# A change to a kernel

A Trainium2 kernel in Tile. Each change is traced through the code before it is run; then its result is given, and at the end why.

## The inputs

The reference program's inputs, by name, type and shape:

~~~text
x: float32 [16, 128, 256]
ctx_2048: float32 [16, 128, 256]
L0_attn_Wq: float32 [256, 2048]
L0_attn_bq: float32 [2048]
L0_attn_Wcmp: float32 [256, 1]
L0_attn_bcmp: float32 [1]
L0_attn_Wk: float32 [256, 128]
L0_attn_bk: float32 [128]
L0_attn_Wv: float32 [256, 128]
L0_attn_bv: float32 [128]
L0_attn_Wlk: float32 [256, 2048]
L0_attn_blk: float32 [2048]
L0_attn_Wlv: float32 [256, 2048]
L0_attn_blv: float32 [2048]
L0_attn_qn_w: float32 [128]
L0_attn_kn_w: float32 [128]
L0_attn_Wo: float32 [2048, 256]
L0_attn_bo: float32 [256]
L0_xattn_Wq: float32 [256, 256]
L0_xattn_bq: float32 [256]
L0_xattn_Wkv: float32 [256, 512]
L0_xattn_bkv: float32 [512]
L0_xattn_Wp: float32 [256, 256]
L0_xattn_bp: float32 [256]
L0_ffn_w_gate_up: float32 [2048, 256]
L0_ffn_w_down: float32 [256, 1024]
L1_attn_Wq: float32 [256, 256]
L1_attn_Wk: float32 [256, 256]
L1_attn_Wv: float32 [256, 256]
L1_attn_Wo: float32 [256, 256]
L1_xattn_context_lens: int32 [1]
L1_xattn_Wq: float32 [256, 256]
L1_xattn_bq: float32 [256]
L1_xattn_gq: float32 [256]
L1_xattn_Wk: float32 [256, 256]
L1_xattn_bk: float32 [256]
L1_xattn_gk: float32 [256]
L1_xattn_Wv: float32 [256, 256]
L1_xattn_bv: float32 [256]
L1_xattn_Wk_img: float32 [256, 256]
L1_xattn_bk_img: float32 [256]
L1_xattn_gk_img: float32 [256]
L1_xattn_Wv_img: float32 [256, 256]
L1_xattn_bv_img: float32 [256]
L1_xattn_Wo: float32 [256, 256]
L1_xattn_bo: float32 [256]
L1_ffn_gate_w: float32 [16, 256]
L1_ffn_w1: float32 [16, 352, 256]
L1_ffn_w2: float32 [16, 256, 176]
L1_ffn_shared_w1: float32 [704, 256]
L1_ffn_shared_w2: float32 [256, 352]
~~~

## The kernel

This version passes the check below. Parts that the changes do not touch are left out, as marked.

~~~python
import math
from contextlib import ExitStack
import numpy as np
import concourse.bass as bass
import concourse.tile as tile
from concourse import mybir
from concourse._compat import with_exitstack
from concourse.masks import make_identity
F32 = mybir.dt.float32
BF16 = mybir.dt.bfloat16
U8 = mybir.dt.uint8
U16 = mybir.dt.uint16
AF = mybir.ActivationFunctionType
ALU = mybir.AluOpType
AX = mybir.AxisListType
PSUM = bass.MemoryType.PSUM
P = 128
HID = 256
NB = 16
NT = NB * P
NG = 4
G = 512
NEG = -1e30
ROUND = 12582912.0
def bc(ap, axis, n):
    a = ap.unsqueeze(axis)
    shape = list(a.shape)
    shape[axis] = n
    return a.to_broadcast(shape)
@with_exitstack
def decoder(ctx: ExitStack, tc: tile.TileContext, w: dict, out: bass.AP):
    nc = tc.nc
    const = ctx.enter_context(tc.tile_pool(name="const", bufs=1))
    stat = ctx.enter_context(tc.tile_pool(name="stat", bufs=4))
    def exp_tables():
        nc.scalar.preload_act_table_set("natural_log_exp_and_others")
    exp_tables()
    xT = [const.tile([P, 2, G], F32, name=f"xT{g}") for g in range(NG)]
    xs = [const.tile([P, HID], F32, name=f"x{t}") for t in range(NB)]
# ... lines 40 to 42 left out
    ctxT_dram = w["ctxT"].rearrange("(k p) n -> p k n", p=P)
    def xTt(t, k):
        return xT[t // 4][:, k, (t % 4) * P : (t % 4 + 1) * P]
    ident = const.tile([P, P], F32, name="ident")
    make_identity(nc, ident)
    ident16 = const.tile([P, P], BF16, name="ident16")
    nc.vector.tensor_copy(ident16, ident)
    eps5 = const.tile([P, 1], F32, name="eps5")
    nc.gpsimd.memset(eps5, 1e-5)
    eps6 = const.tile([P, 1], F32, name="eps6")
    nc.gpsimd.memset(eps6, 1e-6)
    def load_w(pool, name, engine=None):
        ap = w[name]
        k, n = ap.shape[0] // P, ap.shape[1]
        t = pool.tile([P, k, n], F32, name=f"w_{name}")
        (engine or nc.sync).dma_start(out=t, in_=ap.rearrange("(k p) n -> p k n", p=P))
        return t
    def load_row(pool, ap, name, tag=None, bufs=None):
        n = ap.shape[0]
        kw = {} if tag is None else {"tag": tag, "bufs": bufs}
        t = pool.tile([P, n], F32, name=name, **kw)
        nc.gpsimd.dma_start(out=t, in_=ap.partition_broadcast(P))
        return t
    def rsqrt(dst, src, scale, eps):
        nc.scalar.activation(dst, src, AF.Ln, bias=eps, scale=scale)
        nc.scalar.activation(dst, dst, AF.Exp, scale=-0.5)
    def norm(g, last=False):
        mv = stat.tile([P, 4, 2], F32, tag="ln_mv", name="ln_mv")
        for i in range(4):
            st = stat.tile([P, 6], F32, tag="ln_st", name="ln_st")
            nc.vector.bn_stats(out=st, in_=xs[4 * g + i])
            nc.vector.bn_aggr(out=mv[:, i, :], in_=st)
        rstd = stat.tile([P, 4], F32, tag="ln_rstd", name="ln_rstd")
        rsqrt(rstd, mv[:, :, 1], 1.0, eps5)
        for i in range(4):
            t = 4 * g + i
            nc.vector.tensor_scalar(
                xs[t], xs[t], mv[:, i, 0:1], rstd[:, i : i + 1], ALU.subtract, ALU.mult
            )
            if last:
                nc.sync.dma_start(out=out[t * P : (t + 1) * P, :], in_=xs[t])
    def norm_T(g, k, psum, tag):
        pt = psum.tile([P, 4, P], F32, tag=tag, name="ln_pt")
        for i in range(4):
            nc.tensor.transpose(pt[:, i, :], xs[4 * g + i][:, k * P : (k + 1) * P], ident)
        nc.scalar.copy(xT[g][:, k, :], pt.rearrange("p a b -> p (a b)"))
    def layernorm(g, psum, tag, last=False):
        norm(g, last)
        if not last:
            for k in range(2):
                norm_T(g, k, psum, tag)
    def split3(a, parts):
        for n, part in enumerate(parts):
            nc.vector.tensor_copy(part, a)
            if n < 2:
                nc.vector.tensor_tensor(a, a, part, ALU.subtract)
    NH, D = 16, 128
    NC4 = P // 4
    NK = NC4 + P
    with ExitStack() as ph:
        pool = ph.enter_context(tc.tile_pool(name="l0a", bufs=1))
        wk = ph.enter_context(tc.tile_pool(name="l0a_k", bufs=2))
        ps = ph.enter_context(tc.tile_pool(name="l0a_ps", bufs=2, space=PSUM))
        wcmp = pool.tile([P, 2, 1], F32, name="wcmp")
        nc.sync.dma_start(out=wcmp, in_=w["L0_attn_Wcmp"].rearrange("(k p) n -> p k n", p=P))
        rope_t = pool.tile([P, 4, 32], F32, name="rope_t")
# ... lines 109 to 114 left out
        wts, bias = {}, {}
        for hg in range(4):
            cols = slice(hg * G, (hg + 1) * G)
            for nm in ("Wlk", "Wq", "Wlv"):
                t = wts[nm, hg] = pool.tile([P, 2, G], F32, name=f"{nm}_{hg}")
# ... lines 120 to 127 left out
            t = wts["Wo", hg] = pool.tile([P, 4, HID], F32, name=f"Wo_{hg}")
            nc.sync.dma_start(out=t, in_=w["L0_attn_Wo"][cols, :].rearrange("(h p) n -> p h n", p=P))
        blv = pool.tile([P, NH], F32, name="blv")
# ... lines 131 to 134 left out
        mask = pool.tile([P, 2, NK], BF16, name="mask")
# ... lines 136 to 147 left out
        gains = pool.tile([P, 64], F32, name="gains")
        nc.vector.tensor_tensor(gains, qn[:, 64:128], kn[:, 64:128], ALU.mult)
        def rope_tables(gain, at, scale, name):
            a = pool.tile([P, 2, 32], F32, name=f"{name}_a")
            b = pool.tile([P, 2, 32], F32, name=f"{name}_b")
            cos, sin = rope_t[:, at, :], rope_t[:, at + 1, :]
            for o, s, wt, k in (
                (a[:, 0, :], cos, gain[:, 0:32], scale),
                (a[:, 1, :], sin, gain[:, 0:32], scale),
                (b[:, 0, :], sin, gain[:, 32:64], -scale),
                (b[:, 1, :], cos, gain[:, 32:64], scale),
            ):
                nc.vector.scalar_tensor_tensor(o, s, k, wt, ALU.mult, ALU.mult)
            return a, b
# ... lines 162 to 165 left out
        def rope(dst, y, tables):
            a, b = tables
            nh = y.shape[1]
            ta = wk.tile([P, 4, 2, 32], F32, tag="rope_a", name="rope_a")
            tb = wk.tile([P, 4, 2, 32], F32, tag="rope_b", name="rope_b")
# ... lines 171 to 179 left out
        entT = pool.tile([P, 2, NB * NC4], F32, name="entT")
        ckT = pool.tile([P, NB * NC4], F32, name="ckT")
        wcmp_b = pool.tile([P, 2, P], F32, name="wcmp_b")
        nc.vector.tensor_copy(wcmp_b, wcmp.to_broadcast([P, 2, P]))
        cvz = [pool.tile([P, 4, D], F32, name=f"cvz{n}") for n in range(3)]
        for t in cvz:
            nc.gpsimd.memset(t, 0.0)
        def entries(g):
            pl = ps.tile([P, NC4 * 4, 4], F32, tag="proj", name="pl")
# ... lines 189 to 192 left out
            lg = wk.tile([P, P, 4], F32, tag="big0", name="lg", bufs=1)
            nc.vector.tensor_scalar(lg, pl, bcmp, None, ALU.add)
            mx = wk.tile([P, P], F32, tag="mx0", name="mx0", bufs=1)
# ... lines 196 to 201 left out
            for k in range(2):
                we = wk.tile([P, P, 4], F32, tag="big1", name="we", bufs=1)
                nc.gpsimd.tensor_tensor(we, lg, xT[g][:, k, :].rearrange("p (c r) -> p c r", r=4), ALU.mult)
                nc.vector.tensor_reduce(entT[:, k, g * P : (g + 1) * P], we, AX.X, ALU.add)
        def entry_keys(g):
            pk = ps.tile([P, D], F32, tag="proj", name="pk")
# ... lines 208 to 211 left out
            ck = wk.tile([P, 1, D], F32, tag="ck", name="ck", bufs=1)
            nc.vector.tensor_tensor(ck[:, 0, :], pk, bk_c, ALU.add)
            sq = wk.tile([P, D], F32, tag="cksq", name="cksq", bufs=1)
            ss = stat.tile([P, 1], F32, tag="ckss", name="ckss")
            nc.scalar.activation(sq, ck[:, 0, :], AF.Square, accum_out=ss)
            rs = stat.tile([P, 1], F32, tag="ckrs", name="ckrs")
# ... lines 218 to 222 left out
        def entry_keysT(g, ck):
            pt = ps.tile([P, P], F32, tag="tp", name="pt0")
            nc.tensor.transpose(pt, ck[:, 0, :], ident)
            nc.scalar.copy(ckT[:, g * P : (g + 1) * P], pt)
        def entry_values(b):
            pv = ps.tile([P, D], F32, tag="tp", name="pv0")
            for k in range(2):
                ent = wk.tile([P, 4, NC4], F32, tag="ent", name="ent")
                nc.gpsimd.tensor_copy(ent, bc(entT[:, k, b * NC4 : (b + 1) * NC4], 1, 4))
                nc.tensor.matmul(
                    pv, lhsT=ent.rearrange("p a b -> p (a b)"), rhs=wv_c[:, k, :], start=k == 0, stop=k == 1
                )
            for h in range(4):
                r = slice(NC4 * h, NC4 * h + NC4)
                nc.vector.tensor_tensor(cvz[b % 3][r, h, :], pv[r], bv_c[r], ALU.add)
        def project(b, hg, nm):
            pp = ps.tile([P, 4, D], F32, tag="proj", name="proj")
            for k in range(2):
                nc.tensor.matmul(
                    pp.rearrange("p h d -> p (h d)"), lhsT=xTt(b, k), rhs=wts[nm, hg][:, k, :], start=k == 0, stop=k == 1
                )
            return pp
        def normed(b, hg, st, nm, bn, n):
            pp = project(b, hg, nm)
            t = st[nm] = wk.tile([P, 4, D], F32, tag=f"raw_{nm}", name=f"raw_{nm}")
            nc.vector.tensor_tensor(t, pp, bias[bn, hg].rearrange("p (h d) -> p h d", h=4), ALU.add)
            sq = wk.tile([P, 4, D], F32, tag="sq", name="sq")
            nc.scalar.activation(sq, t, AF.Square)
            nc.vector.tensor_reduce(st["ss"][:, n, :], sq, AX.X, ALU.add)
            rope(t, t, (rope_k, rope_q)[n])
            if n == 0:
                nc.gpsimd.tensor_tensor(t[:, :, 64:128], t[:, :, 64:128], bc(gains, 1, 4), ALU.mult)
        def norms(st):
            rs = st["rs"] = stat.tile([P, 2, 4], F32, tag="rms_rs", name="rms_rs")
            rsqrt(rs, st["ss"], 1.0 / D, eps6)
            nc.gpsimd.tensor_tensor(st["Wlk"], st["Wlk"], bc(rs[:, 0, :], 2, D), ALU.mult)
        def values(b, hg, st):
            pp = project(b, hg, "Wlv")
            t = st["Wlv"] = wk.tile([P, 4, D], F32, tag="raw_Wlv", name="raw_Wlv", bufs=3)
            nc.scalar.copy(t, pp)
        def transposed(b, st):
            kT = st["kT"] = wk.tile([P, 4, NK], F32, tag="kT", name="kT")
            nc.gpsimd.tensor_copy(kT[:, :, 0:NC4], bc(ckT[:, b * NC4 : (b + 1) * NC4], 1, 4))
            qT = st["qT"] = wk.tile([P, 4, P], F32, tag="qT", name="qT")
            for nm, dst in (("Wlk", kT[:, :, NC4:NK]), ("Wq", qT)):
                pt = ps.tile([P, 4, P], F32, tag="tp", name="tp_qk")
                for h in range(4):
                    nc.tensor.transpose(pt[:, h, :], st[nm][:, h, :], ident)
                nc.scalar.copy(dst, pt)
        def scores(st):
            sc = ps.tile([P, 2, G], F32, tag="sc", name="sc", bufs=1)
# ... lines 274 to 288 left out
            cs = wk.tile([P, 4, NC4], F32, tag="csc", name="csc")
# ... lines 290 to 292 left out
            nm = stat.tile([P, 4], F32, tag="lm", name="lm")
# ... lines 294 to 297 left out
            sums = stat.tile([P, 2, 4], F32, tag="sums", name="sums")
            pls = st["pls"] = wk.tile([P, 4, P], F32, tag="pls", name="pls")
# ... lines 300 to 308 left out
            t8 = stat.tile([P, 4, 8], F32, tag="t8", name="t8")
            rep = wk.tile([P, 4, NC4], F32, tag="crep", name="crep")
# ... lines 311 to 315 left out
            m = stat.tile([P, 4], F32, tag="cm", name="cm")
# ... lines 317 to 319 left out
            pcs = st["pcs"] = wk.tile([P, 4, NC4], F32, tag="pcs", name="pcs")
# ... lines 321 to 326 left out
        def weightsT(st):
            pt = ps.tile([P, 4, P], F32, tag="tp", name="tp_p")
            for h in range(4):
                nc.tensor.transpose(pt[:, h, :], st["pls"][:, h, :], ident)
            st["plT"] = wk.tile([P, 4, P], F32, tag="plT", name="plT")
            nc.scalar.copy(st["plT"], pt)
            pt = ps.tile([P, P], F32, tag="tp", name="tp_c")
            nc.tensor.transpose(pt, st["pcs"].rearrange("p h c -> p (h c)"), ident)
            st["pcT"] = wk.tile([P, P], F32, tag="pcT", name="pcT")
            nc.vector.tensor_copy(st["pcT"], pt)
        def contexts(b, st):
            pm = ps.tile([P, 4, P], F32, tag="pm", name="pm", bufs=1)
            for h in range(4):
                nc.tensor.matmul(pm[:, h, :], lhsT=st["Wlv"][:, h, :], rhs=st["plT"][:, h, :], start=True, stop=False)
                nc.tensor.matmul(pm[:, h, :], lhsT=cvz[b % 3][:, h, :], rhs=st["pcT"], start=False, stop=True)
            st["mT"] = wk.tile([P, 4, P], F32, tag="mT", name="mT")
            nc.scalar.activation(st["mT"], pm, AF.Copy, scale=0.5)
        outs = {}
        def output(b, hg, st):
            if hg == 0:
                outs[b] = ps.tile([P, HID], F32, tag="po", name="po", bufs=1)
# ... lines 348 to 357 left out
        def output_bias():
            pb = ps.tile([P, HID], F32, tag="po", name="pb", bufs=1)
            for h in range(NH):
                rep = wk.tile([P, P], F32, tag="blv_b", name="blv_b")
                nc.gpsimd.tensor_copy(rep, blv[:, h : h + 1].to_broadcast([P, P]))
                nc.tensor.matmul(pb, lhsT=rep, rhs=wts["Wo", h // 4][:, h % 4, :], start=h == 0, stop=h == NH - 1)
            nc.vector.scalar_tensor_tensor(bo, pb, 0.5, bo, ALU.mult, ALU.add)
            for t in range(NB):
                nc.gpsimd.tensor_tensor(xs[t], xs[t], bo, ALU.add)
        steps = [(b, hg) for b in range(NB) for hg in range(4)]
        states, cks = {}, {}
        def at(n):
            return (*steps[n], states[n]) if 0 <= n < len(steps) else None
        with tc.manual_schedule(engines={mybir.EngineType.PE}):
            entries(0)
            for n in range(len(steps) + 6):
                if n < len(steps):
                    states[n] = {"ss": stat.tile([P, 2, 4], F32, tag="rms_ss", name="rms_ss")}
# ... lines 376 to 412 left out
    with ExitStack() as ph:
        pool = ph.enter_context(tc.tile_pool(name="l0x", bufs=1))
        kT = pool.tile([P, 8, NT], BF16, name="kT")
        vq = pool.tile([P, NB, HID], BF16, name="vq")
        sv = pool.tile([P, 2], F32, name="sv")
# ... lines 418 to 421 left out
        rows3 = [pool.tile([P, 16, 64], BF16, name=f"rows3_{i}") for i in range(4)]
        for t in rows3:
            nc.gpsimd.memset(t, 0.0)
        qz = [pool.tile([P, 2, 8, P], BF16, name=f"qz{i}") for i in range(4)]
        for t in qz:
            nc.gpsimd.memset(t, 0.0)
        def quantised(wk, lhsT, weights, bias, scale, psum, tag):
            pq = psum.tile([P, 16, 16], F32, tag=tag, name="pq")
# ... lines 430 to 433 left out
            a = wk.tile([P, 16, 16], F32, tag="qa", name="qa", bufs=2)
            nc.vector.tensor_tensor(a, pq, bias.rearrange("p (h d) -> p h d", h=16), ALU.add)
            s = stat.tile([P, 16], F32, tag="qs", name="qs")
            nc.vector.tensor_reduce(s, a, AX.X, ALU.max, apply_absolute_value=True)
            nc.vector.tensor_scalar(s, s, scale / 127.0, 1e-8, ALU.mult, ALU.max)
            r = stat.tile([P, 16], F32, tag="qr", name="qr")
# ... lines 440 to 444 left out
        def transposed3(rows, psum, tag):
            pt = psum.tile([P, 8, P], BF16, tag=tag, name="pt3")
            for i in range(8):
                nc.tensor.transpose(pt[:, i, :], rows[:, 2 * i : 2 * i + 2, :].rearrange("p h d -> p (h d)"), ident16)
            return pt
        def query_rows(t, wk, psum, tag):
            a, s = quantised(wk, lambda k: xTt(t, k), wq, bq, 0.25, psum, tag)
            rows = rows3[2 + t % 2]
            nc.vector.tensor_scalar(
                rows[:, :, 0:48].rearrange("p h (r d) -> p h r d", r=3), bc(a, 2, 3), ROUND, ROUND, ALU.add, ALU.subtract
            )
            return rows, s
        def query_cols(t, rows, psum, tag):
            pt = transposed3(rows, psum, tag)
            for hh in range(2):
                half = slice(64 * hh, 64 * hh + 64)
                nc.scalar.copy(qz[t % 4][half, hh], pt[half])
            return qz[t % 4]
        qs = {}
        with tc.tile_pool(name="l0x_1", bufs=1) as p1, tc.tile_pool(name="l0x_p0", bufs=2, space=PSUM) as ps0:
            ctxT = p1.tile([P, 2, NT], F32, name="ctxT")
# ... lines 466 to 469 left out
            bv = p1.tile([P, 2], F32, name="bv_x")
            nc.gpsimd.dma_start(out=bv, in_=w["L0_xattn_bv2"])
            vT = p1.tile([P, 2, NT], F32, name="vT")
            vqT = p1.tile([P, 2, NT], BF16, name="vqT")
            for c in range(2):
                for g in range(NG):
                    pv = ps0.tile([P, G], F32, tag="pv", name="pv")
# ... lines 477 to 487 left out
            rv = stat.tile([P, 2], F32, tag="rv", name="rv")
# ... lines 489 to 492 left out
            for t4 in range(NG):
                pt = ps0.tile([P, 4, 2, P], BF16, tag="pt3", name="ptv")
# ... lines 495 to 518 left out
        wp4 = pool.tile([P, 4, HID], F32, name="wp4")
# ... lines 520 to 523 left out
        ln255 = pool.tile([P, 1], F32, name="ln255")
        nc.gpsimd.memset(ln255, math.log(255.0))
        wk = ph.enter_context(tc.tile_pool(name="l0x_k", bufs=2))
        ps = ph.enter_context(tc.tile_pool(name="l0x_ps", bufs=1, space=PSUM))
        groups = {}
        def group(gp):
            ssum = stat.tile([P, 2, 16], F32, tag="ssum", name="ssum", bufs=3)
            ot = wk.tile([P, 2, 2, 2 * P], F32, tag="ot", name="ot")
            groups[gp] = (None, ssum, ot)
        def scores(gp, i, u, half, hh, st):
            qT, sq = qs[2 * gp + u]
            s = ps.tile([P, 2, G], F32, tag="s", name="s", bufs=3)
# ... lines 536 to 547 left out
        def exponent(st):
            nm = stat.tile([P, 2], F32, tag="snm", name="snm")
            nc.vector.tensor_reduce(nm, st["mx"], AX.X, ALU.max, negate=True)
            st["nm"] = stat.tile([P, 2], F32, tag="snl", name="snl")
            nc.scalar.activation(st["nm"], nm, AF.Identity, bias=ln255)
        def weights8(gp, i, u, hh, st):
            a = wk.tile([P, 2 * G], U16, tag="a", name="a", bufs=5)
            nc.scalar.activation(
                a.bitcast(U8),
                st["e"][hh].rearrange("p a b -> p (a b)"),
                AF.Exp,
                bias=st["nm"][:, hh : hh + 1],
                accum_out=groups[gp][1][:, u, 2 * i + hh : 2 * i + hh + 1],
            )
            at = wk.tile([P, 8, P], U16, tag="at", name="at", bufs=4)
            nc.sync.dma_start_transpose(out=at, in_=a)
            st["at"].append(at)
        def spread(u, hh, st, aT):
            nc.gpsimd.tensor_copy(
                aT[:, :, hh, u * P : (u + 1) * P].rearrange("p (b j) q -> p b j q", j=2),
                st["at"][hh].bitcast(U8).rearrange("p b (q j) -> p b j q", j=2),
            )
        def context(i, chunks, aT, o):
            c = i // 4
            for n in chunks:
                nc.tensor.matmul(
                    o.rearrange("p a b -> p (a b)"),
                    lhsT=vq[:, n, c * P : (c + 1) * P],
                    rhs=aT[:, n].rearrange("p a b -> p (a b)"),
                    start=n == 0,
                    stop=n == NB - 1,
                )
        def sums(gp):
            _, ssum, ot = groups[gp]
            r = stat.tile([P, 2, 16], F32, tag="or", name="or")
            nc.vector.reciprocal(r, ssum)
            rbs = []
            for u in range(2):
                rb = wk.tile([P, 16, 16], F32, tag="rb", name="rb")
                nc.vector.tensor_copy(rb, bc(r[:, u, :], 2, 16))
                rbs.append(rb)
            groups[gp] = (rbs, ssum, ot)
        def divide(gp, u):
            rbs, _, ot = groups[gp]
            pt = ps.tile([P, 2, P], F32, tag="misc", name="pt_r")
            for c in range(2):
                nc.tensor.transpose(pt[:, c, :], rbs[u][:, 8 * c : 8 * c + 8, :].rearrange("p h d -> p (h d)"), ident)
            own = ot[:, :, :, u * P : (u + 1) * P]
            nc.vector.tensor_tensor(own, own, bc(pt, 2, 2), ALU.mult)
        def output(gp, u):
            ot, t = groups[gp][2], 2 * gp + u
            py = ps.tile([P, HID], F32, tag="misc", name="py")
            for c in range(4):
                nc.tensor.matmul(
                    py, lhsT=ot[:, c // 2, c % 2, u * P : (u + 1) * P], rhs=wp4[:, c, :], start=c == 0, stop=c == 3
                )
            nc.vector.tensor_tensor(xs[t], xs[t], py, ALU.add)
        steps = [(gp, i, u) for gp in range(NB // 2) for i in range(8) for u in range(2)]
        states, aTs, os = {}, {}, {}
        turns = {(7, 0): (0, 3), (7, 1): (3, 6), (8, 0): (6, 8), (8, 1): (8, 11), (9, 0): (11, 13), (9, 1): (13, 16)}
        with tc.manual_schedule(engines={mybir.EngineType.PE}):
            rows = {}
            for n in range(len(steps) + 12):
                now = steps[n] if n < len(steps) else None
                if now is not None:
                    if n % 16 == 0:
                        group(n // 16)
                    states[n] = {
                        "e": [wk.tile([P, 2, 2 * G], F32, tag="e", name="e", bufs=4) for _ in range(2)],
                        "mx": stat.tile([P, 2, 2], F32, tag="smx", name="smx"),
                        "at": [],
                    }
                for part in range(2):
                    for hh in range(2):
# ... lines 622 to 625 left out
                        if 0 <= q < len(steps) and turn in turns:
                            gp, i, _ = steps[q]
                            if turn == (7, 0):
                                os[gp, i] = ps.tile([P, 2, 2 * P], F32, tag="o", name="o")
# ... lines 630 to 639 left out
                    if 0 <= n - 2 < len(steps):
                        gp, i, u = steps[n - 2]
                        if part == 0 and u == 0:
                            aTs[gp, i] = wk.tile([P, NB, 2, 2 * P], BF16, tag="aT", name="aT")
# ... lines 644 to 664 left out
    with ExitStack() as ph:
        pool = ph.enter_context(tc.tile_pool(name="l0f", bufs=1))
        wk = ph.enter_context(tc.tile_pool(name="l0f_k", bufs=2))
        ps = ph.enter_context(tc.tile_pool(name="l0f_ps", bufs=2, space=PSUM))
        wgu = load_w(pool, "L0_ffn_gu")
        wd = load_w(pool, "L0_ffn_d")
        NI = 1024 // P
        with tc.manual_schedule(engines={mybir.EngineType.Activation}):
            for g in range(NG):
                hT = []
                for i in range(NI):
                    pgu = []
                    for n, tag in enumerate(("gate", "up")):
                        pp = ps.tile([P, G], F32, tag=tag, name=tag)
# ... lines 679 to 682 left out
                    h = wk.tile([P, G], F32, tag="h", name="h", bufs=NI + 4)
# ... lines 684 to 686 left out
                for i4 in range(4):
                    t = 4 * g + i4
                    py = ps.tile([P, HID], F32, tag="py", name="py")
                    for i in range(NI):
                        nc.tensor.matmul(
                            py, lhsT=hT[i][:, i4 * P : (i4 + 1) * P], rhs=wd[:, i, :], start=i == 0, stop=i == NI - 1
                        )
                    nc.vector.tensor_tensor(xs[t], xs[t], py, ALU.add)
            exp_tables()
            for g in range(NG):
                layernorm(g, ps, "py")
    def own_rows(pool, rows, name):
        d = rows // 4
        m = pool.tile([P, 4], F32, name=name)
        nc.gpsimd.memset(m, 1.0)
        for at in range(0, P, rows):
            for base, step, cm in ((0, -d, 1), (d - 1, d, -1)):
                nc.gpsimd.affine_select(
                    out=m[at : at + rows],
                    in_=m[at : at + rows],
                    compare_op=ALU.is_ge,
                    fill=0.0,
                    base=base,
                    pattern=[[step, 4]],
                    channel_multiplier=cm,
                )
        return m
    def places(pool, d, name):
        n = 32 // d
        m = pool.tile([P, HID // d, n, d], F32, name=name)
        nc.gpsimd.memset(m, 0.0)
        by_place = m.rearrange("p (c r j) q d -> p c r j q d", r=n, j=4)
        for r in range(n):
            for c in range(2):
                nc.gpsimd.memset(by_place[:, c, r, :, r, :], 1.0)
        return m
    def placed(v, own, d, dst):
        nc.gpsimd.tensor_tensor(dst, bc(v.rearrange("p (h d) -> p h d", d=d), 2, 32 // d), own, ALU.mult)
    def masked_keys(wk, kT, own):
        kz = wk.tile([P, 4, P], F32, tag="kz", name="kz", bufs=4)
        nc.gpsimd.tensor_tensor(kz, bc(kT, 1, 4), bc(own, 2, P), ALU.mult)
        return kz
    def attend_scores(wk, psum, qT, kz, blocks, mask):
        sc = psum.tile([P, 2, 4, P], F32, tag="sc", name="sc", bufs=2)
        if mask is not None:
            for b in range(2):
                nc.tensor.matmul(
                    sc[:, b].rearrange("p j k -> p (j k)"), lhsT=ident16, rhs=mask, start=True, stop=False
                )
        for b, r in enumerate(blocks):
            nc.tensor.matmul(
                sc[:, b].rearrange("p j k -> p (j k)"),
                lhsT=qT[r],
                rhs=kz[r].rearrange("p j k -> p (j k)"),
                start=mask is None,
                stop=True,
            )
        sc = sc.rearrange("p b j k -> p (b j) k")
        mx = stat.tile([P, 8], F32, tag="amx", name="amx")
        nc.vector.tensor_reduce(mx, sc, AX.X, ALU.max)
        pr = wk.tile([P, 8, P], F32, tag="pr", name="pr", bufs=4)
        nc.vector.tensor_tensor(pr, sc, bc(mx, 2, P), ALU.subtract)
        nc.scalar.activation(pr, pr, AF.Exp)
        return pr
    def attend_transpose(wk, psum, pr):
        prT = wk.tile([P, 8, P], F32, tag="prT", name="prT", bufs=4)
        for b in range(2):
            pt = psum.tile([P, 4, P], F32, tag="tp", name="tp", bufs=2)
            for j in range(4):
                nc.tensor.transpose(pt[:, j, :], pr[:, 4 * b + j, :], ident)
            nc.scalar.copy(prT[:, 4 * b : 4 * b + 4, :], pt)
        return prT
    def attend_context(prTs, v, ones, o, head):
        n = v.shape[2]
        for i in range(2):
            for r in range(n):
                for j in range(4):
                    nc.tensor.matmul(
                        o[32 * j : 32 * j + 32, i, :],
                        lhsT=(v[:, head + 4 * r + j] if i == 0 else ones[:, 4 * r]).rearrange("p q d -> p (q d)"),
                        rhs=prTs[r // 2][:, 4 * (r % 2) + j, :],
                        start=r == 0,
                        stop=r == n - 1,
                    )
    def attend_divide(wk, o):
        rs = wk.tile([P, P], F32, tag="ors", name="ors", bufs=2)
        nc.vector.reciprocal(rs, o[:, 1, :])
        oT = wk.tile([P, P], F32, tag="oT", name="oT", bufs=4)
        nc.vector.tensor_tensor(oT, o[:, 0, :], rs, ALU.mult)
        return oT
    def attend_weights(pool, name, d):
        n = 32 // d
        t = pool.tile([P, 2, HID], F32, name=f"z_{name}")
        src = w[name].rearrange("(c r j d) n -> r j d c n", c=2, r=n, j=4)
        for j in range(4):
            for r in range(n):
                at = 32 * j + r * d
                nc.sync.dma_start(out=t[at : at + d], in_=src[r, j])
        return t
    def attend_output(psum, t, oTs, wz):
        py = psum.tile([P, HID], F32, tag="misc", name="py", bufs=1)
        for c, oT in enumerate(oTs):
            nc.tensor.matmul(py, lhsT=oT, rhs=wz[:, c, :], start=c == 0, stop=c == 1)
        nc.vector.tensor_tensor(xs[t], xs[t], py, ALU.add)
    with ExitStack() as ph:
        pool = ph.enter_context(tc.tile_pool(name="l1a", bufs=1))
        wk = ph.enter_context(tc.tile_pool(name="l1a_k", bufs=2))
        ps = ph.enter_context(tc.tile_pool(name="l1a_ps", bufs=1, space=PSUM))
# ... lines 795 to 797 left out
        wz = attend_weights(pool, "L1_attn_WoT", D1)
        own1 = own_rows(pool, 32, "own1")
        ones1 = places(pool, D1, "ones1")
        causal = pool.tile([P, 4, P], BF16, name="causal")
        nc.gpsimd.memset(causal, 0.0)
        nc.gpsimd.affine_select(
            out=causal, in_=causal, compare_op=ALU.is_ge, fill=NEG, base=0, pattern=[[0, 4], [-1, P]], channel_multiplier=1
        )
        o2 = ps.tile([P, 2, 2, P], F32, name="o2")
        vs, qkT = {}, {}
        def project_a(g, n, c):
            pp = ps.tile([P, G], F32, tag="misc", name="proj")
            for k in range(2):
                nc.tensor.matmul(
                    pp, lhsT=wqk[n][:, k, c * P : (c + 1) * P], rhs=xT[g][:, k, :], start=k == 0, stop=k == 1
                )
            t = qkT[g, n, c] = wk.tile([P, G], F32, tag=f"qkT{n}{c}", name=f"qkT{n}{c}")
            nc.scalar.activation(t, pp, AF.Copy, scale=1.0 / math.sqrt(D1) if n == 0 else 1.0)
        def values_a(t):
            pp = ps.tile([P, HID], F32, tag="misc", name="proj_v")
            for k in range(2):
                nc.tensor.matmul(pp, lhsT=xTt(t, k), rhs=wv[:, k, :], start=k == 0, stop=k == 1)
            v = wk.tile([P, HID], F32, tag="v", name="v")
            nc.scalar.copy(v, pp)
            vs[t] = wk.tile([P, HID // D1, 4, D1], F32, tag="vz", name="vz", bufs=3)
            placed(v, ones1, D1, vs[t])
        steps = [(t, c, e) for t in range(NB) for c in range(2) for e in range(2)]
        kzs, prs, prTs, oTs = {}, {}, {}, {}
# ... lines 826 to 858 left out
    with ExitStack() as ph:
        pool = ph.enter_context(tc.tile_pool(name="l1x", bufs=1))
        wk = ph.enter_context(tc.tile_pool(name="l1x_k", bufs=2))
        ps = ph.enter_context(tc.tile_pool(name="l1x_ps", bufs=1, space=PSUM))
        D2 = 16
        wx = [load_w(pool, f"L1_xattn_{nm}") for nm in ("Wq", "Wk_img")]
        rows = [
            [load_row(pool, w[f"L1_xattn_{nm}"], f"r_{nm}") for nm in pair] for pair in (("bq", "gq"), ("bk_img", "gk_img"))
        ]
        nc.vector.tensor_scalar_mul(rows[0][1], rows[0][1], 0.25)
        wv = load_w(pool, "L1_xattn_Wv_img")
        wz = attend_weights(pool, "L1_xattn_Wo", D2)
        own2 = own_rows(pool, 64, "own2")
        ones2 = places(pool, D2, "ones2")
# ... lines 873 to 876 left out
        o2 = ps.tile([P, 2, 2, P], F32, name="o2")
        ctx, flat, cols, kzs, vs = {}, {}, {}, {}, {}
        def lhs(t, n):
            if n == 0:
                return lambda k: xTt(t, k)
            return lambda k: ctx[t][:, k, :]
        def load_ctx(t):
            ctx[t] = wk.tile([P, 2, P], F32, tag="ctxT", name="ctxT", bufs=4)
            nc.sync.dma_start(out=ctx[t], in_=ctxT_dram[:, :, t * P : (t + 1) * P])
        def normed(t, n):
            bias, gain = rows[n]
            pp = ps.tile([P, HID], F32, tag="misc", name="proj")
            for k in range(2):
                nc.tensor.matmul(pp, lhsT=lhs(t, n)(k), rhs=wx[n][:, k, :], start=k == 0, stop=k == 1)
            a = flat[t, n] = wk.tile([P, HID], F32, tag=f"na{n}", name=f"na{n}", bufs=3)
            nc.vector.tensor_tensor(a, pp, bias, ALU.add)
            sq = wk.tile([P, HID], F32, tag="nsq", name="nsq")
            ss = stat.tile([P, 1], F32, tag="nss", name="nss")
            nc.scalar.activation(sq, a, AF.Square, accum_out=ss)
            rs = stat.tile([P, 1], F32, tag="nrs", name="nrs")
            rsqrt(rs, ss, 1.0 / HID, eps6)
            nc.vector.scalar_tensor_tensor(a, a, rs, gain, ALU.mult, ALU.mult)
        def normedT(t, n):
            a = flat.pop((t, n))
            pt = ps.tile([P, 2, P], F32, tag="tp", name="pt_n", bufs=2)
            for c in range(2):
                nc.tensor.transpose(pt[:, c, :], a[:, c * P : (c + 1) * P], ident)
            aT = cols[t, n] = wk.tile([P, 2, P], F32, tag=f"aT{n}", name=f"aT{n}", bufs=3)
            nc.scalar.copy(aT, pt)
            if n == 1:
                for c in range(2):
                    kzs[t, c] = masked_keys(wk, aT[:, c, :], own2)
        def values_x(t):
            pp = ps.tile([P, HID], F32, tag="misc", name="proj_v")
            for k in range(2):
                nc.tensor.matmul(pp, lhsT=ctx[t][:, k, :], rhs=wv[:, k, :], start=k == 0, stop=k == 1)
            v = wk.tile([P, HID], F32, tag="v", name="v")
            nc.vector.tensor_tensor(v, pp, bv, ALU.add)
            vs[t] = wk.tile([P, HID // D2, 2, D2], F32, tag="vz", name="vz", bufs=5)
            placed(v, ones2, D2, vs[t])
        steps = [(t, c) for t in range(NB) for c in range(2)]
        prs, prTs, oTs = {}, {}, {}
        for t in range(2):
            load_ctx(t)
        with tc.manual_schedule(engines={mybir.EngineType.PE}):
# ... lines 922 to 928 left out
            for n in range(len(steps) + 14):
                if n < len(steps):
                    t, c = steps[n]
                    if c == 0 and t + 2 < NB:
                        load_ctx(t + 2)
                    blocks = [slice(64 * b, 64 * b + 64) for b in range(2)]
                    prs[n] = attend_scores(wk, ps, cols[t, 0][:, c, :], kzs.pop((t, c)), blocks, None)
                if 0 <= n - 3 < len(steps):
                    t, c = steps[n - 3]
                    attend_context([prTs.pop(n - 3)], vs[t], ones2, o2[:, c], 8 * c)
                    oTs[t, c] = attend_divide(wk, o2[:, c])
                if 0 <= n - 2 < len(steps):
                    prTs[n - 2] = attend_transpose(wk, ps, prs.pop(n - 2))
                t, r = n // 2, n % 2
                if r == 0:
                    if t + 1 < NB:
                        normedT(t + 1, 0)
                        normedT(t + 1, 1)
                    if t + 2 < NB:
                        normed(t + 2, 0)
                        normed(t + 2, 1)
                    if t >= 6 and (t - 6) % 4 == 0 and (t - 6) // 4 < NG:
                        norm_T((t - 6) // 4, 0, ps, "misc")
                        norm_T((t - 6) // 4, 1, ps, "misc")
                else:
                    if t + 2 < NB:
                        values_x(t + 2)
                    if 0 <= t - 2 < NB:
                        attend_output(ps, t - 2, [oTs.pop((t - 2, c)) for c in range(2)], wz)
                        if (t - 2) % 4 == 3:
                            norm((t - 2) // 4)
    with ExitStack() as ph:
        pool = ph.enter_context(tc.tile_pool(name="l1f", bufs=1))
        wk = ph.enter_context(tc.tile_pool(name="l1f_k", bufs=2))
        ps = ph.enter_context(tc.tile_pool(name="l1f_ps", bufs=2, space=PSUM))
        NE, IE, IS = 16, 176, 352
        NR = NE * IE
        NI = NR // P
        wr = load_w(pool, "L1_ffn_gate_wT")
        wg = load_w(pool, "L1_ffn_w1g")
        wu = load_w(pool, "L1_ffn_w1u")
        wsh = load_w(pool, "L1_ffn_shared_w1T")
        wd = load_w(pool, "L1_ffn_w2T")
        wsd = pool.tile([P, 3, HID], F32, name="wsd")
        nc.sync.dma_start(out=wsd[:, 0:2, :], in_=w["L1_ffn_shared_w2T"][0 : 2 * P].rearrange("(k p) n -> p k n", p=P))
        nc.sync.dma_start(out=wsd[0 : IS - 2 * P, 2, :], in_=w["L1_ffn_shared_w2T"][2 * P : IS])
        own = pool.tile([96, NR], BF16, name="own")
        nc.gpsimd.memset(own, 1.0)
        for part in range(3):
            o = own[32 * part : 32 * part + 32]
            for base, step, cm in ((0, 1, -IE), (IE - 1, -1, IE)):
                nc.gpsimd.affine_select(
                    out=o, in_=o, compare_op=ALU.is_ge, fill=0.0, base=base, pattern=[[step, NR]], channel_multiplier=cm
                )
        share = pool.tile([96, NT], BF16, name="share")
        cmb3 = [pool.tile([P, 3, 32], BF16, name=f"cmb3_{i}") for i in range(2)]
        for c in cmb3:
            nc.gpsimd.memset(c, 0.0)
        for t in range(NB):
            pl = ps.tile([P, NE], F32, tag="gate", name="pl")
            for k in range(2):
                nc.tensor.matmul(pl, lhsT=xTt(t, k), rhs=wr[:, k, :], start=k == 0, stop=k == 1)
            nm = stat.tile([P, 1], F32, tag="rnm", name="rnm")
            nc.vector.tensor_reduce(nm, pl, AX.X, ALU.max, negate=True)
            pr = wk.tile([P, NE + 2], F32, tag="pr", name="pr")
            nc.vector.memset(pr[:, NE:], -1.0)
            s = stat.tile([P, 1], F32, tag="rsum", name="rsum")
            nc.scalar.activation(pr[:, 0:NE], pl, AF.Exp, bias=nm, accum_out=s)
            nc.vector.reciprocal(s, s)
            nc.vector.tensor_scalar(pr[:, 0:NE], pr[:, 0:NE], s, None, ALU.mult)
            t8 = stat.tile([P, 8], F32, tag="rt8", name="rt8")
            nc.vector.max(out=t8, in_=pr)
            nc.vector.memset(t8[:, 6:8], -1.0)
            rep = wk.tile([P, NE + 2], F32, tag="rrep", name="rrep")
            nc.vector.match_replace(out=rep, in_to_replace=t8, in_values=pr, imm_value=-2.0)
            cmb = wk.tile([P, NE], F32, tag="cmb", name="cmb")
            nc.vector.scalar_tensor_tensor(cmb, rep[:, 0:NE], -1.5, pr[:, 0:NE], ALU.is_lt, ALU.mult)
            split3(cmb, [cmb3[t % 2][:, part, 0:NE] for part in range(3)])
            pt = ps.tile([96, P], BF16, tag="up", name="pt_r")
            nc.tensor.transpose(pt, cmb3[t % 2].rearrange("p a b -> p (a b)"), ident16)
            nc.vector.tensor_copy(share[:, t * P : (t + 1) * P], pt)
        def gated(g, rows, gate, up, spread=None):
            pgu = []
            for wt, tag in ((gate, "gate"), (up, "up")):
                pp = ps.tile([P, G], F32, tag=tag, name=tag)
                for k in range(2):
                    nc.tensor.matmul(pp[:rows], lhsT=wt[:, k, :], rhs=xT[g][:, k, :], start=k == 0, stop=k == 1)
                pgu.append(pp)
            h = wk.tile([P, G], F32, tag="h", name="h", bufs=NI + 3 + 3)
            nc.scalar.activation(h[:rows], pgu[0][:rows], AF.Silu)
            nc.vector.tensor_tensor(h[:rows], h[:rows], pgu[1][:rows], ALU.mult)
            if spread is not None:
                psh = ps.tile([P, G], F32, tag="share", name="psh")
                nc.tensor.matmul(psh, lhsT=spread, rhs=share[:, g * G : (g + 1) * G], start=True, stop=True)
                nc.vector.tensor_tensor(h, h, psh, ALU.mult)
            return h
        for g in range(NG):
            parts = []
            for i in range(3):
                at, rows = i * P, min(P, IS - i * P)
                h = gated(g, rows, wsh[:, :, at : at + rows], wsh[:, :, IS + at : IS + at + rows])
                parts.append((h, wsd[:rows, i, :], rows))
            for i in range(NI):
                at = slice(i * P, (i + 1) * P)
                parts.append((gated(g, P, wg[:, :, at], wu[:, :, at], own[:, at]), wd[:, i, :], P))
            for i4 in range(4):
                t = 4 * g + i4
                py = ps.tile([P, HID], F32, tag="py", name="py")
                for n, (h, wt, rows) in enumerate(parts):
                    nc.tensor.matmul(
                        py, lhsT=h[:rows, i4 * P : (i4 + 1) * P], rhs=wt, start=n == 0, stop=n == len(parts) - 1
                    )
                nc.vector.tensor_tensor(xs[t], xs[t], py, ALU.add)
            layernorm(g, ps, "py", last=True)
_NAMES = [
# ... lines 1044 to 1049 left out
def _rope_tables():
    inv = np.float32(1.0) / np.float32(10000.0) ** (np.arange(32, dtype=np.float32) * np.float32(2.0 / 64))
    tok = np.arange(P, dtype=np.float32)[:, None] * inv[None, :]
    end = (4 * (np.arange(P) % 32) + 3).astype(np.float32)[:, None] * inv[None, :]
    return np.stack([np.cos(tok), np.sin(tok), np.cos(end), np.sin(end)], axis=1).astype(np.float32)
def kernel(**inputs):
# ... lines 1056 to 1079 left out
    for n, v in arrays.items():
        v = np.ascontiguousarray(v)
        feed[f"in_{n}"] = v
        aps[n] = nc.dram_tensor(f"in_{n}", v.shape, mybir.dt.from_np(v.dtype), kind="ExternalInput").ap()
    out = nc.dram_tensor("out", (NT, HID), F32, kind="ExternalOutput").ap()
# ... lines 1085 to 1089 left out
~~~

## The check

Each version is built for the chip and then run in the instruction-level simulator with its race detector on. The run must end, and the outputs must be finite and agree with the reference within bounds. A version can fail by a data race, a semaphore race, a deadlock, NaN or inf, wrong values, a read of memory that it has not written, or a refusal by the build. The simulator fills memory that was never written with NaN and refuses most reads of bytes that still belong to an earlier tile. Tile gives a tile its slot at its first write; tiles of one tag take their slots in the order in which the code first writes them, while other ready work may be reordered; a deadlock over slots is found when the kernel is built.

## Change 1, to the kernel above

~~~diff
--- before.py
+++ after.py
@@ -695,6 +695,57 @@
             exp_tables()
             for g in range(NG):
                 layernorm(g, ps, "py")
+    NE, IE, IS = 16, 176, 352
+    NR = NE * IE
+    NI = NR // P
+    moe = ctx.enter_context(tc.tile_pool(name="l1f", bufs=1))
+    rk = ctx.enter_context(tc.tile_pool(name="l1r", bufs=2))
+    own = moe.tile([96, NR], BF16, name="own")
+    share = moe.tile([96, NT], BF16, name="share")
+    cmb3 = [moe.tile([P, 3, 32], BF16, name=f"cmb3_{i}") for i in range(2)]
+    moe_w = {}
+    def moe_load():
+        moe_w["r"] = load_w(moe, "L1_ffn_gate_wT")
+        moe_w["sh"] = load_w(moe, "L1_ffn_shared_w1T")
+        moe_w["g"] = load_w(moe, "L1_ffn_w1g")
+        moe_w["u"] = load_w(moe, "L1_ffn_w1u")
+        wsd = moe_w["sd"] = moe.tile([P, 3, HID], F32, name="wsd")
+        nc.sync.dma_start(out=wsd[:, 0:2, :], in_=w["L1_ffn_shared_w2T"][0 : 2 * P].rearrange("(k p) n -> p k n", p=P))
+        nc.sync.dma_start(out=wsd[0 : IS - 2 * P, 2, :], in_=w["L1_ffn_shared_w2T"][2 * P : IS])
+        moe_w["d"] = load_w(moe, "L1_ffn_w2T")
+        nc.gpsimd.memset(own, 1.0)
+        for part in range(3):
+            o = own[32 * part : 32 * part + 32]
+            for base, step, cm in ((0, 1, -IE), (IE - 1, -1, IE)):
+                nc.gpsimd.affine_select(
+                    out=o, in_=o, compare_op=ALU.is_ge, fill=0.0, base=base, pattern=[[step, NR]], channel_multiplier=cm
+                )
+        for c in cmb3:
+            nc.gpsimd.memset(c, 0.0)
+    def route(t, psum, tag):
+        pl = psum.tile([P, NE], F32, tag=tag, name="pl")
+        for k in range(2):
+            nc.tensor.matmul(pl, lhsT=xTt(t, k), rhs=moe_w["r"][:, k, :], start=k == 0, stop=k == 1)
+        nm = stat.tile([P, 1], F32, tag="rnm", name="rnm")
+        nc.vector.tensor_reduce(nm, pl, AX.X, ALU.max, negate=True)
+        pr = rk.tile([P, NE + 2], F32, tag="rpr", name="rpr")
+        nc.vector.memset(pr[:, NE:], -1.0)
+        s = stat.tile([P, 1], F32, tag="rsum", name="rsum")
+        nc.scalar.activation(pr[:, 0:NE], pl, AF.Exp, bias=nm, accum_out=s)
+        nc.vector.reciprocal(s, s)
+        nc.vector.tensor_scalar(pr[:, 0:NE], pr[:, 0:NE], s, None, ALU.mult)
+        t8 = stat.tile([P, 8], F32, tag="rt8", name="rt8")
+        nc.vector.max(out=t8, in_=pr)
+        nc.vector.memset(t8[:, 6:8], -1.0)
+        rep = rk.tile([P, NE + 2], F32, tag="rrep", name="rrep")
+        nc.vector.match_replace(out=rep, in_to_replace=t8, in_values=pr, imm_value=-2.0)
+        cmb = rk.tile([P, NE], F32, tag="cmb", name="cmb")
+        nc.vector.scalar_tensor_tensor(cmb, rep[:, 0:NE], -1.5, pr[:, 0:NE], ALU.is_lt, ALU.mult)
+        split3(cmb, [cmb3[t % 2][:, part, 0:NE] for part in range(3)])
+    def route_T(t, psum, tag):
+        pt = psum.tile([96, P], BF16, tag=tag, name="pt_r")
+        nc.tensor.transpose(pt, cmb3[t % 2].rearrange("p a b -> p (a b)"), ident16)
+        nc.vector.tensor_copy(share[:, t * P : (t + 1) * P], pt)
     def own_rows(pool, rows, name):
         d = rows // 4
         m = pool.tile([P, 4], F32, name=name)
@@ -804,6 +855,7 @@
             out=causal, in_=causal, compare_op=ALU.is_ge, fill=NEG, base=0, pattern=[[0, 4], [-1, P]], channel_multiplier=1
         )
         o2 = ps.tile([P, 2, 2, P], F32, name="o2")
+        moe_load()
         vs, qkT = {}, {}
         def project_a(g, n, c):
             pp = ps.tile([P, G], F32, tag="misc", name="proj")
@@ -933,80 +985,36 @@
                         load_ctx(t + 2)
                     blocks = [slice(64 * b, 64 * b + 64) for b in range(2)]
                     prs[n] = attend_scores(wk, ps, cols[t, 0][:, c, :], kzs.pop((t, c)), blocks, None)
+                t, r = n // 2, n % 2
+                if r == 0 and t + 2 < NB:
+                    normed(t + 2, 1)
+                if r == 1 and 0 <= t - 2 < NB:
+                    attend_output(ps, t - 2, [oTs.pop((t - 2, c)) for c in range(2)], wz)
+                    if (t - 2) % 4 == 3:
+                        norm((t - 2) // 4)
                 if 0 <= n - 3 < len(steps):
-                    t, c = steps[n - 3]
-                    attend_context([prTs.pop(n - 3)], vs[t], ones2, o2[:, c], 8 * c)
-                    oTs[t, c] = attend_divide(wk, o2[:, c])
+                    u, c = steps[n - 3]
+                    attend_context([prTs.pop(n - 3)], vs[u], ones2, o2[:, c], 8 * c)
+                    oTs[u, c] = attend_divide(wk, o2[:, c])
                 if 0 <= n - 2 < len(steps):
                     prTs[n - 2] = attend_transpose(wk, ps, prs.pop(n - 2))
-                t, r = n // 2, n % 2
-                if r == 0:
-                    if t + 1 < NB:
-                        normedT(t + 1, 0)
-                        normedT(t + 1, 1)
-                    if t + 2 < NB:
+                if r == 0 and t + 1 < NB:
+                    normedT(t + 1, 1)
+                    normedT(t + 1, 0)
+                if t + 2 < NB:
+                    if r == 0:
                         normed(t + 2, 0)
-                        normed(t + 2, 1)
-                    if t >= 6 and (t - 6) % 4 == 0 and (t - 6) // 4 < NG:
-                        norm_T((t - 6) // 4, 0, ps, "misc")
-                        norm_T((t - 6) // 4, 1, ps, "misc")
-                else:
-                    if t + 2 < NB:
+                    else:
                         values_x(t + 2)
-                    if 0 <= t - 2 < NB:
-                        attend_output(ps, t - 2, [oTs.pop((t - 2, c)) for c in range(2)], wz)
-                        if (t - 2) % 4 == 3:
-                            norm((t - 2) // 4)
+                if t >= 6 and (t - 6) % 4 == 0 and (t - 6) // 4 < NG - 1:
+                    norm_T((t - 6) // 4, r, ps, "misc")
+                if r == 0 and 0 <= t - 8 < 4:
+                    route(t - 8, ps, "misc")
+                if r == 0 and 0 <= t - 9 < 4:
+                    route_T(t - 9, ps, "misc")
     with ExitStack() as ph:
-        pool = ph.enter_context(tc.tile_pool(name="l1f", bufs=1))
         wk = ph.enter_context(tc.tile_pool(name="l1f_k", bufs=2))
         ps = ph.enter_context(tc.tile_pool(name="l1f_ps", bufs=2, space=PSUM))
-        NE, IE, IS = 16, 176, 352
-        NR = NE * IE
-        NI = NR // P
-        wr = load_w(pool, "L1_ffn_gate_wT")
-        wg = load_w(pool, "L1_ffn_w1g")
-        wu = load_w(pool, "L1_ffn_w1u")
-        wsh = load_w(pool, "L1_ffn_shared_w1T")
-        wd = load_w(pool, "L1_ffn_w2T")
-        wsd = pool.tile([P, 3, HID], F32, name="wsd")
-        nc.sync.dma_start(out=wsd[:, 0:2, :], in_=w["L1_ffn_shared_w2T"][0 : 2 * P].rearrange("(k p) n -> p k n", p=P))
-        nc.sync.dma_start(out=wsd[0 : IS - 2 * P, 2, :], in_=w["L1_ffn_shared_w2T"][2 * P : IS])
-        own = pool.tile([96, NR], BF16, name="own")
-        nc.gpsimd.memset(own, 1.0)
-        for part in range(3):
-            o = own[32 * part : 32 * part + 32]
-            for base, step, cm in ((0, 1, -IE), (IE - 1, -1, IE)):
-                nc.gpsimd.affine_select(
-                    out=o, in_=o, compare_op=ALU.is_ge, fill=0.0, base=base, pattern=[[step, NR]], channel_multiplier=cm
-                )
-        share = pool.tile([96, NT], BF16, name="share")
-        cmb3 = [pool.tile([P, 3, 32], BF16, name=f"cmb3_{i}") for i in range(2)]
-        for c in cmb3:
-            nc.gpsimd.memset(c, 0.0)
-        for t in range(NB):
-            pl = ps.tile([P, NE], F32, tag="gate", name="pl")
-            for k in range(2):
-                nc.tensor.matmul(pl, lhsT=xTt(t, k), rhs=wr[:, k, :], start=k == 0, stop=k == 1)
-            nm = stat.tile([P, 1], F32, tag="rnm", name="rnm")
-            nc.vector.tensor_reduce(nm, pl, AX.X, ALU.max, negate=True)
-            pr = wk.tile([P, NE + 2], F32, tag="pr", name="pr")
-            nc.vector.memset(pr[:, NE:], -1.0)
-            s = stat.tile([P, 1], F32, tag="rsum", name="rsum")
-            nc.scalar.activation(pr[:, 0:NE], pl, AF.Exp, bias=nm, accum_out=s)
-            nc.vector.reciprocal(s, s)
-            nc.vector.tensor_scalar(pr[:, 0:NE], pr[:, 0:NE], s, None, ALU.mult)
-            t8 = stat.tile([P, 8], F32, tag="rt8", name="rt8")
-            nc.vector.max(out=t8, in_=pr)
-            nc.vector.memset(t8[:, 6:8], -1.0)
-            rep = wk.tile([P, NE + 2], F32, tag="rrep", name="rrep")
-            nc.vector.match_replace(out=rep, in_to_replace=t8, in_values=pr, imm_value=-2.0)
-            cmb = wk.tile([P, NE], F32, tag="cmb", name="cmb")
-            nc.vector.scalar_tensor_tensor(cmb, rep[:, 0:NE], -1.5, pr[:, 0:NE], ALU.is_lt, ALU.mult)
-            split3(cmb, [cmb3[t % 2][:, part, 0:NE] for part in range(3)])
-            pt = ps.tile([96, P], BF16, tag="up", name="pt_r")
-            nc.tensor.transpose(pt, cmb3[t % 2].rearrange("p a b -> p (a b)"), ident16)
-            nc.vector.tensor_copy(share[:, t * P : (t + 1) * P], pt)
         def gated(g, rows, gate, up, spread=None):
             pgu = []
             for wt, tag in ((gate, "gate"), (up, "up")):
@@ -1026,11 +1034,18 @@
             parts = []
             for i in range(3):
                 at, rows = i * P, min(P, IS - i * P)
+                wsh = moe_w["sh"]
                 h = gated(g, rows, wsh[:, :, at : at + rows], wsh[:, :, IS + at : IS + at + rows])
-                parts.append((h, wsd[:rows, i, :], rows))
+                parts.append((h, moe_w["sd"][:rows, i, :], rows))
             for i in range(NI):
                 at = slice(i * P, (i + 1) * P)
-                parts.append((gated(g, P, wg[:, :, at], wu[:, :, at], own[:, at]), wd[:, i, :], P))
+                parts.append((gated(g, P, moe_w["g"][:, :, at], moe_w["u"][:, :, at], own[:, at]), moe_w["d"][:, i, :], P))
+                if g == 0 and i == 1:
+                    for k in range(2):
+                        norm_T(NG - 1, k, ps, "py")
+                if g + 1 < NG and i % 4 == 3 and i // 4 < 4:
+                    route(4 * g + 4 + i // 4, ps, "py")
+                    route_T(4 * g + 4 + i // 4, ps, "py")
             for i4 in range(4):
                 t = 4 * g + i4
                 py = ps.tile([P, HID], F32, tag="py", name="py")
~~~

### Trace

1. Hunks in order.
 - Hunk 1: after the L0 FFN, opens pools `l1f` (bufs=1) and `l1r` (bufs=2) on the outer `ctx`, makes `own`, `share` and `cmb3`, and defines `moe_load`, `route`, `route_T`.
 - Hunk 2: calls `moe_load()` inside the `l1a` phase, after `o2`.
 - Hunk 3: reorders the `l1x` loop, moves four routings into it under PSUM tag "misc", drops `norm_T` of group 3 there, and deletes the old setup and routing loop of the last phase.
 - Hunk 4: reads weights through `moe_w`, and places `norm_T(3)` and the routing of tiles 4 to 15 between `gated` calls under PSUM tag "py".

2. Names. Does a later rebinding reach the new closures? `own` in `divide` is a local, and in `masked_keys` and `placed` it is a parameter. `ctx` becomes a dict in `l1x`, but both `ctx.enter_context(...)` calls of hunk 1 stand earlier. `NI` is 8 while the L0 FFN is traced and becomes 22 afterwards; `gated` reads 22 for `bufs=NI + 3 + 3`. Closed by position in the text.

3. Who writes the moved tiles? `own` is written by `nc.gpsimd.memset(own, 1.0)` and the selects in `moe_load`. `cmb3` is zeroed there, so columns 16 to 31 of each part are defined before the transpose. The tail slice of `wsd` is read only at `[:rows]`, rows = 352 - 256 = 96, which its second DMA writes. Each `moe_w` key used ("r", "sh", "g", "u", "sd", "d") is assigned.

4. The `l1x` order. At n=2t+1, `attend_output(t-2)` now precedes `attend_context` of step n-3=2t-2, which is (t-1, 0). Is `oTs[t-2, 1]` present? Its step index is 2t-3, handled at n=2t, the trip before. For t=2, n=5: steps 0 and 1 were handled at n=3 and n=4. For t=17, n=35: step 31 was handled at n=34. The key exists every time. The renaming to `u` keeps `t` intact for the later lines of the trip.

5. Keys and queries. `attend_scores` at n=2t needs `cols[t, 0]` and `kzs[t, c]`; `normedT(t, ...)` ran at r=0 of t-1. `flat[t+1, n]` came from `normed` at t-1. With `na0` and `na1` at bufs=3, at most two of each are pending. The startup of tiles 0 and 1 is left out.

6. `norm_T` in the loop. `norm(0)` runs at t=5, r=1; `norm_T(0, 0)` at t=6, r=0 and `norm_T(0, 1)` at r=1. Does it overwrite `xT[0]` too early? At t=6 the projection reads tile 8, in group 2. Group 1 goes at t=10 while tile 12 is projected, and group 2 at t=14 while projections end with tile 15. `norm(3)` is at t=17; its transposes are now in the FFN at g=0, i=1.

7. Routing in the loop. `route(t-8)` runs for t=8 to 11, after both halves of group 0 at t=6. In one trip `route(t-8)` and `route_T(t-9)` use opposite parities of `cmb3`. At t=10, `route(2)` rewrites `cmb3[0]`, after `route_T(0)` at t=9; the tracked read orders it. At t=12 only `route_T(3)` remains.

8. Routing in the FFN. At g=0, i=3, 7, 11, 15 give tiles 4 to 7; at g=2 the same trips give 12 to 15. Group 3's `xT` is written at g=0, i=1. Each group's `share` columns precede its `gated` calls with `spread`. Group 0's come from step 7.

9. PSUM. In `l1x`: `sc` is 4096 bytes, two banks, bufs=2, so four; "tp" two; "misc" one; `o2` one: eight. In `l1f_ps`: gate, up, share and py at two each: eight. The new tiles `pl` [P,16] F32 and `pt_r` [96,P] BF16 use existing tags. "misc" has one slot, but each tile in it is evacuated by ops that need no later "misc" tile, so no cycle shows. The transpose output is BF16 with BF16 input, unit step and even runs, which stays legal; the fp32 matmul output goes to F32.

10. SBUF. `l1f` used to coexist only with the last phase; now it coexists with `l1a` and `l1x`. In bytes per partition:
 - const: `xT` 4×4096 = 16384, `xs` 16×1024 = 16384, identities 768, eps 64: 33600.
 - stat, slots padded to 32 bytes: printed tags at four buffers 4096, and `ssum` 384: 4480.
 - `l1f`: `g`, `u` and `d` are 22528 each, 67584; `sh` 5632; `sd` 3072; `r` 128; `own` 2816×2 = 5632; `share` 4096; `cmb3` 384: 86528.
 - `l1r`: 192 + 192 + 128 = 512.
 Together 125120 before a phase opens.

11. `l1x` on top of that.
 - Pool: `wx` 4096, four rows 4096, `wv` 2048, `wz` 2048, `ones2` 16×2×16×4 = 2048, `own2` 32: 14368. `bv` is created in a left-out line; added to a [P,HID] tile in `values_x`, an F32 row would be 1024 more.
 - `l1x_k`: `ctxT` 4×1024 = 4096; `na0`, `na1` 6144; `nsq` 2048; `aT0`, `aT1` 6144; `kz` 4×2048 = 8192; `v` 2048; `vz` 5×2048 = 10240; `pr` 4×4096 = 16384; `prT` 16384; `ors` 1024; `oT` 2048: 74752.
 Printed total: 125120 + 14368 + 74752 = 214240, or 215264 with `bv`.

12. The limit. The Trainium skill's SBUF page gives 224 KiB active less 16 KiB of DMA descriptor scratch, about 208 KiB, which is 212992 bytes. The printed sum passes it by 1248, and with `bv` by 2272. Could padding alone explain it? Unpadded, stat falls to about 3232 and the rest by under 200, leaving about 213850 with `bv`, still over.

13. Does the old layout agree with that limit? In `l0x` the printed tiles make 38080 + 69696 + 96256 = 204032 plus left-out weights, below 212992. The old last phase held about 182 KB, and the old `l1x` about 127 KB. None contradicts the limit.

14. `l1a` under the same load: `wqk` 4096, `wv` 2048, `wz` 2048, `own1` 32, `ones1` 4096, `causal` 1024, then `qkT` 16384, `v` 2048, `vz` 3×4096 = 12288, and, if its left-out loop uses the shared attention helpers, `kz` 8192, `pr` and `prT` 32768, `ors` and `oT` 3072. That is 88096, giving 213216, over by 224. This one hangs on left-out lines and padding; `l1x` does not need it.

15. Weighing. Order, keys, slots and PSUM close. The SBUF sum does not: keeping 86528 bytes of expert weights and masks live through `l1x` takes the phase past the usable size, which allocation would meet before any run. The remaining doubt is the builder's exact usable size, since the margin is only about 2 KiB. The forecast is a build refused for lack of SBUF space.

Verdict before the run: the build refuses it (chance of passing: 27 in 100).

### Result

The version was refused by the build.

~~~text
ValueError: Not enough space for pool "l1a_k" with 73 kb per partition, max_allocated=0 in MemoryType.SB. There was 72.625 kb per partition left
  Pool allocated at kernel.py:844
  line 1101, in kernel: decoder(tc, aps, out)
~~~

## Trying a fix

Step 14 found this fault: 13344 bytes of `l1a`, then `l1a_k` at 74752 bytes, the message's 73 kb, against 72.625 kb (74368) left, so 384 short. Step 11's `l1x`, with its likely `bv`, would fall about 2432 short. Trimming scratch buffers in both phases keeps the early weights.

~~~diff
--- before.py
+++ after.py
@@ -870,5 +870,5 @@
             for k in range(2):
                 nc.tensor.matmul(pp, lhsT=xTt(t, k), rhs=wv[:, k, :], start=k == 0, stop=k == 1)
-            v = wk.tile([P, HID], F32, tag="v", name="v")
+            v = wk.tile([P, HID], F32, tag="v", name="v", bufs=1)
             nc.scalar.copy(v, pp)
             vs[t] = wk.tile([P, HID // D1, 4, D1], F32, tag="vz", name="vz", bufs=3)
@@ -943,5 +943,5 @@
             a = flat[t, n] = wk.tile([P, HID], F32, tag=f"na{n}", name=f"na{n}", bufs=3)
             nc.vector.tensor_tensor(a, pp, bias, ALU.add)
-            sq = wk.tile([P, HID], F32, tag="nsq", name="nsq")
+            sq = wk.tile([P, HID], F32, tag="nsq", name="nsq", bufs=1)
             ss = stat.tile([P, 1], F32, tag="nss", name="nss")
             nc.scalar.activation(sq, a, AF.Square, accum_out=ss)
@@ -963,7 +963,7 @@
             for k in range(2):
                 nc.tensor.matmul(pp, lhsT=ctx[t][:, k, :], rhs=wv[:, k, :], start=k == 0, stop=k == 1)
-            v = wk.tile([P, HID], F32, tag="v", name="v")
+            v = wk.tile([P, HID], F32, tag="v", name="v", bufs=1)
             nc.vector.tensor_tensor(v, pp, bv, ALU.add)
-            vs[t] = wk.tile([P, HID // D2, 2, D2], F32, tag="vz", name="vz", bufs=5)
+            vs[t] = wk.tile([P, HID // D2, 2, D2], F32, tag="vz", name="vz", bufs=4)
             placed(v, ones2, D2, vs[t])
         steps = [(t, c) for t in range(NB) for c in range(2)]
~~~

`l1a_k` drops by 1024 bytes to 73728, leaving 640 spare. `l1x_k` drops by 4096 to 70656, about 1664 below what should remain. At n=2t+1 only `vs` of tiles t-1 to t+2 are live, so four `vz` slots suffice; `v` and `nsq` are read by nothing later than their own helper. The remaining risks are left-out `l1x` tiles and a fault in the reordered loops that the refusal hid. Chance of passing: 83 in 100.

The patched version passed the check.

The pass confirms that both attention pools now fit in the simulator's build; the patched version was not run on a chip. The patch cures the refusal for the check. It gives up double buffering of `v` and `nsq`, and one of five `vz` slots in `l1x`. `vz` is not "scratch": later matmuls read it. The forecast's 1664 rests on `bv`, made in a left-out line. Of the patch, only `bufs=1` on `v` in `values_a` acts on the pool that the message names: it frees 1024 bytes where 384 were short. The other lines act on `l1x_k`, and no run tested them alone.

## Why change 1 failed

A pool must fit in what the pools still open leave, as the build's message states; the Trainium skill's SBUF page, about 208 KiB usable on trn2, agrees in size. Before the change `l1f` opened only in the last phase's `ExitStack`, after `l1a` and `l1x` had closed, and that protected the tiles of both attention phases.

On a chip. The build refuses this version, so no program exists and nothing reaches a chip.

The trace in hindsight. The forecast was right; the phase it put first was not. Steps 10 to 12 counted `l1f` as live alongside the attention phases.

Step 15, "keeping 86528 bytes of expert weights and masks live through `l1x` takes the phase past": `l1a` is refused first, as it opens earlier.

Step 14, "over by 224": the shortfall is 384. The 160 bytes between lie in left-out lines, padding or the builder's exact usable size; nothing printed decides which.

Step 14 guessed that the left-out `l1a` loop uses the shared helpers; the pool size in the message equals the sum made with them and supports that. The size of `bv` rested on a left-out line.

The overflow in `l1x` was never shown by a run; in the patched version the sum of step 11 falls from 215264 to 211168, under about 208 KiB.

To carry over. When a change moves a phase's pool to the outer context so that its weights load early, add its bytes to every phase it now spans, in program order, with each tag times its `bufs`. Take the first phase that exceeds the usable SBUF as the one the build will refuse.
